# Stage B attention: regrouping the probability-times-value matmuls into a high pass and a low pass per head

A Trainium2 kernel in raw Bass, reviewed for correctness before it was run.

## The reference

~~~python
import numpy as np
import jax
import jax.numpy as jnp
def _softmax(x, axis=-1):
    return jax.nn.softmax(x, axis=axis)
def _gelu(x):
    return jax.nn.gelu(x, approximate=True)
def _silu(x):
    return jax.nn.silu(x)
def _sigmoid(x):
    return jax.nn.sigmoid(x)
def _layernorm(x, axis=-1, eps=1e-05):
    m = jnp.mean(x, axis=axis, keepdims=True)
    v = jnp.var(x, axis=axis, keepdims=True)
    return (x - m) / jnp.sqrt(v + eps)
def _scatter_add(tgt, idx, src, axis=0):
    return tgt.at[idx].add(src)
def _segment_sum(src, seg, n):
    return jax.ops.segment_sum(src, seg, n)
kernel_name = 'mk_sandwich_d1_jaxref_r4_06d1b7'
def setup_inputs(seed: int=0):
    np.random.seed(seed)
    _w = jnp.asarray
    def _L0_attn_setup():
        import jax, jax.numpy as jnp
        import numpy as np
        D_MODEL = 256
        D_STATE = 16
        D_CONV = 4
        EXPAND = 2
        D_INNER = D_MODEL * EXPAND
        B = 1
        L = 512
        key = jax.random.key(seed)
        ks = jax.random.split(key, 8)
        s = lambda k, shape, scale: jax.random.normal(k, shape, dtype=jnp.float32) * scale
        return {'x': jax.random.normal(ks[0], (B, L, D_MODEL), dtype=jnp.float32), 'in_proj_w': s(ks[1], (D_INNER * 2, D_MODEL), D_MODEL ** (-0.5)), 'conv_w': s(ks[2], (D_INNER, 1, D_CONV), D_CONV ** (-0.5)), 'conv_b': jnp.zeros((D_INNER,), jnp.float32), 'x_proj_w': s(ks[3], (2 * D_STATE + 1, D_INNER), D_INNER ** (-0.5)), 'dt_proj_w': s(ks[4], (D_INNER, 1), 1.0), 'dt_proj_b': jnp.zeros((D_INNER,), jnp.float32), 'A_log': jnp.log(jnp.broadcast_to(jnp.arange(1, D_STATE + 1, dtype=jnp.float32), (D_INNER, D_STATE))), 'D': jnp.ones((D_INNER,), jnp.float32), 'out_proj_w': s(ks[5], (D_MODEL, D_INNER), D_INNER ** (-0.5))}
    _L0_attn_in = _L0_attn_setup()
    def _L0_ffn_setup():
        import jax, jax.numpy as jnp
        import numpy as np
        D, H, P, E, K, F = (256, 16, 64, 8, 2, 1024)
        B, S = (2, 512)
        NROT = 32
        BASE = 10000.0
        EPS = 1e-05
        def _ln(x, g, b):
            m = jnp.mean(x, -1, keepdims=True)
            v = jnp.mean(jnp.square(x - m), -1, keepdims=True)
            return (x - m) * jax.lax.rsqrt(v + EPS) * g + b
        def _rope(x):
            xr, xp = (x[..., :NROT], x[..., NROT:])
            half = NROT // 2
            inv = BASE ** (-jnp.arange(half, dtype=jnp.float32) / half)
            ang = jnp.arange(x.shape[2], dtype=jnp.float32)[:, None] * inv[None, :]
            cos, sin = (jnp.cos(ang), jnp.sin(ang))
            x1, x2 = (xr[..., :half], xr[..., half:])
            xr = jnp.concatenate([x1 * cos - x2 * sin, x1 * sin + x2 * cos], -1)
            return jnp.concatenate([xr, xp], -1)
        def _gate(x, Wsel):
            s = jax.nn.sigmoid(jnp.einsum('bsd,hed->bhse', x, Wsel))
            _, idx = jax.lax.top_k(s, K)
            mask = jax.nn.one_hot(idx, E, dtype=s.dtype).sum(-2)
            return s * mask
        def _moe_attn(x, Wq, Wk, Wv, Wo, Wsel_v, Wsel_o):
            q = _rope(jnp.einsum('bsd,hdp->bhsp', x, Wq))
            k = _rope(jnp.einsum('bsd,hdp->bhsp', x, Wk))
            gv = _gate(x, Wsel_v)
            v = jnp.einsum('bsd,bhse,hedp->bhsp', x, gv, Wv)
            att = jax.nn.softmax(jnp.einsum('bhsp,bhtp->bhst', q, k) / np.sqrt(P), axis=-1)
            o = jnp.einsum('bhst,bhtp->bhsp', att, v)
            go = _gate(x, Wsel_o)
            return jnp.einsum('bhsp,bhse,hepd->bsd', o, go, Wo)
        key = jax.random.key(seed)
        ks = jax.random.split(key, 10)
        f = lambda k, sh: jax.random.normal(k, sh, jnp.float32) * 0.02
        return dict(src=jax.random.normal(ks[0], (B, S, D), jnp.float32), Wq=f(ks[1], (H, D, P)), Wk=f(ks[2], (H, D, P)), Wv=f(ks[3], (H, E, D, P)), Wo=f(ks[4], (H, E, P, D)), Wsel_v=f(ks[5], (H, E, D)), Wsel_o=f(ks[6], (H, E, D)), ln1_g=jnp.ones(D, jnp.float32), ln1_b=jnp.zeros(D, jnp.float32), ln2_g=jnp.ones(D, jnp.float32), ln2_b=jnp.zeros(D, jnp.float32), W1=f(ks[7], (D, F)), b1=jnp.zeros(F, jnp.float32), W2=f(ks[8], (F, D)), b2=jnp.zeros(D, jnp.float32))
    _L0_ffn_in = _L0_ffn_setup()
    _d = {'L0_attn_x': _L0_attn_in['x'], 'L0_attn_in_proj_w': _L0_attn_in['in_proj_w'], 'L0_attn_conv_w': _L0_attn_in['conv_w'], 'L0_attn_conv_b': _L0_attn_in['conv_b'], 'L0_attn_x_proj_w': _L0_attn_in['x_proj_w'], 'L0_attn_dt_proj_w': _L0_attn_in['dt_proj_w'], 'L0_attn_dt_proj_b': _L0_attn_in['dt_proj_b'], 'L0_attn_A_log': _L0_attn_in['A_log'], 'L0_attn_D': _L0_attn_in['D'], 'L0_attn_out_proj_w': _L0_attn_in['out_proj_w'], 'L0_ffn_Wq': _L0_ffn_in['Wq'], 'L0_ffn_Wk': _L0_ffn_in['Wk'], 'L0_ffn_Wv': _L0_ffn_in['Wv'], 'L0_ffn_Wo': _L0_ffn_in['Wo'], 'L0_ffn_Wsel_v': _L0_ffn_in['Wsel_v'], 'L0_ffn_Wsel_o': _L0_ffn_in['Wsel_o'], 'L0_ffn_ln1_g': _L0_ffn_in['ln1_g'], 'L0_ffn_ln1_b': _L0_ffn_in['ln1_b'], 'L0_ffn_ln2_g': _L0_ffn_in['ln2_g'], 'L0_ffn_ln2_b': _L0_ffn_in['ln2_b'], 'L0_ffn_W1': _L0_ffn_in['W1'], 'L0_ffn_b1': _L0_ffn_in['b1'], 'L0_ffn_W2': _L0_ffn_in['W2'], 'L0_ffn_b2': _L0_ffn_in['b2']}
    _x0 = _d['L0_attn_x']
    _d['L0_attn_x'] = jax.random.normal(jax.random.fold_in(jax.random.key(seed), 1), (8, 512, 256), dtype=_x0.dtype)
    del _x0
    return _d
def reference(L0_attn_x, L0_attn_in_proj_w, L0_attn_conv_w, L0_attn_conv_b, L0_attn_x_proj_w, L0_attn_dt_proj_w, L0_attn_dt_proj_b, L0_attn_A_log, L0_attn_D, L0_attn_out_proj_w, L0_ffn_Wq, L0_ffn_Wk, L0_ffn_Wv, L0_ffn_Wo, L0_ffn_Wsel_v, L0_ffn_Wsel_o, L0_ffn_ln1_g, L0_ffn_ln1_b, L0_ffn_ln2_g, L0_ffn_ln2_b, L0_ffn_W1, L0_ffn_b1, L0_ffn_W2, L0_ffn_b2):
    def _L0_attn_ref(x, in_proj_w, conv_w, conv_b, x_proj_w, dt_proj_w, dt_proj_b, A_log, D, out_proj_w):
        import jax, jax.numpy as jnp
        import numpy as np
        D_MODEL = 256
        D_STATE = 16
        D_CONV = 4
        EXPAND = 2
        D_INNER = D_MODEL * EXPAND
        B = 1
        L = 512
        Bb = x.shape[0]
        xz = x @ in_proj_w.T
        x_ssm, z = jnp.split(xz, 2, axis=-1)
        xt = jnp.swapaxes(x_ssm, 1, 2)
        xc = jax.lax.conv_general_dilated(xt, conv_w, window_strides=(1,), padding=[(D_CONV - 1, 0)], feature_group_count=D_INNER, dimension_numbers=('NCH', 'OIH', 'NCH'))
        xc = xc + conv_b[None, :, None]
        xc = jax.nn.silu(jnp.swapaxes(xc, 1, 2))
        A = -jnp.exp(A_log)
        xp = xc @ x_proj_w.T
        dt_r = xp[..., :1]
        Bv = xp[..., 1:1 + D_STATE]
        Cv = xp[..., 1 + D_STATE:]
        dt = jax.nn.softplus(dt_r @ dt_proj_w.T + dt_proj_b)
        dA = jnp.exp(dt[..., None] * A)
        dBx = dt[..., None] * Bv[:, :, None, :] * xc[..., None]
        def step(h, inps):
            dA_t, dBx_t, C_t = inps
            h = dA_t * h + dBx_t
            y = jnp.einsum('bdn,bn->bd', h, C_t)
            return (h, y)
        h0 = jnp.zeros((Bb, D_INNER, D_STATE), x.dtype)
        _, ys = jax.lax.scan(step, h0, (jnp.swapaxes(dA, 0, 1), jnp.swapaxes(dBx, 0, 1), jnp.swapaxes(Cv, 0, 1)))
        y = jnp.swapaxes(ys, 0, 1) + xc * D
        return y * jax.nn.silu(z) @ out_proj_w.T
    def _L0_ffn_ref(src, Wq, Wk, Wv, Wo, Wsel_v, Wsel_o, ln1_g, ln1_b, ln2_g, ln2_b, W1, b1, W2, b2):
        import jax, jax.numpy as jnp
        import numpy as np
        D, H, P, E, K, F = (256, 16, 64, 8, 2, 1024)
        B, S = (2, 512)
        NROT = 32
        BASE = 10000.0
        EPS = 1e-05
        def _ln(x, g, b):
            m = jnp.mean(x, -1, keepdims=True)
            v = jnp.mean(jnp.square(x - m), -1, keepdims=True)
            return (x - m) * jax.lax.rsqrt(v + EPS) * g + b
        def _rope(x):
            xr, xp = (x[..., :NROT], x[..., NROT:])
            half = NROT // 2
            inv = BASE ** (-jnp.arange(half, dtype=jnp.float32) / half)
            ang = jnp.arange(x.shape[2], dtype=jnp.float32)[:, None] * inv[None, :]
            cos, sin = (jnp.cos(ang), jnp.sin(ang))
            x1, x2 = (xr[..., :half], xr[..., half:])
            xr = jnp.concatenate([x1 * cos - x2 * sin, x1 * sin + x2 * cos], -1)
            return jnp.concatenate([xr, xp], -1)
        def _gate(x, Wsel):
            s = jax.nn.sigmoid(jnp.einsum('bsd,hed->bhse', x, Wsel))
            _, idx = jax.lax.top_k(s, K)
            mask = jax.nn.one_hot(idx, E, dtype=s.dtype).sum(-2)
            return s * mask
        def _moe_attn(x, Wq, Wk, Wv, Wo, Wsel_v, Wsel_o):
            q = _rope(jnp.einsum('bsd,hdp->bhsp', x, Wq))
            k = _rope(jnp.einsum('bsd,hdp->bhsp', x, Wk))
            gv = _gate(x, Wsel_v)
            v = jnp.einsum('bsd,bhse,hedp->bhsp', x, gv, Wv)
            att = jax.nn.softmax(jnp.einsum('bhsp,bhtp->bhst', q, k) / np.sqrt(P), axis=-1)
            o = jnp.einsum('bhst,bhtp->bhsp', att, v)
            go = _gate(x, Wsel_o)
            return jnp.einsum('bhsp,bhse,hepd->bsd', o, go, Wo)
        src2 = _moe_attn(src, Wq, Wk, Wv, Wo, Wsel_v, Wsel_o)
        src = src + src2
        src = _ln(src, ln1_g, ln1_b)
        src2 = jax.nn.relu(src @ W1 + b1) @ W2 + b2
        src = src + src2
        return _ln(src, ln2_g, ln2_b)
    x = L0_attn_x
    x = x + _layernorm(_L0_attn_ref(_layernorm(x, axis=-1), L0_attn_in_proj_w, L0_attn_conv_w, L0_attn_conv_b, L0_attn_x_proj_w, L0_attn_dt_proj_w, L0_attn_dt_proj_b, L0_attn_A_log, L0_attn_D, L0_attn_out_proj_w), axis=-1)
    x = x + _layernorm(_L0_ffn_ref(_layernorm(x, axis=-1), L0_ffn_Wq, L0_ffn_Wk, L0_ffn_Wv, L0_ffn_Wo, L0_ffn_Wsel_v, L0_ffn_Wsel_o, L0_ffn_ln1_g, L0_ffn_ln1_b, L0_ffn_ln2_g, L0_ffn_ln2_b, L0_ffn_W1, L0_ffn_b1, L0_ffn_W2, L0_ffn_b2), axis=-1)
    return x
_drawn_inputs = setup_inputs
def setup_inputs(seed=0):
    import zlib
    import numpy as np
    out = dict(_drawn_inputs(seed))
    spreads = {'L0_attn_conv_b': (0.0, 0.1),
     'L0_attn_dt_proj_b': (0.0, 0.1),
     'L0_attn_D': (1.0, 0.2),
     'L0_ffn_ln1_g': (1.0, 0.2),
     'L0_ffn_ln1_b': (0.0, 0.1),
     'L0_ffn_ln2_g': (1.0, 0.2),
     'L0_ffn_ln2_b': (0.0, 0.1),
     'L0_ffn_b1': (0.0, 0.487),
     'L0_ffn_b2': (0.0, 0.1)}
    factors = {'L0_ffn_Wq': 8.0,
     'L0_ffn_Wk': 8.0,
     'L0_ffn_Wv': 8.0,
     'L0_ffn_Wo': 8.0,
     'L0_ffn_Wsel_v': 8.0,
     'L0_ffn_Wsel_o': 8.0}
    for name, (base, spread) in spreads.items():
        noise = np.random.default_rng([zlib.crc32(name.encode()), seed]).standard_normal(out[name].shape)
        drawn = base * np.exp(spread * noise) if base else spread * noise
        out[name] = jnp.asarray(drawn.astype(out[name].dtype))
    for name, factor in factors.items():
        out[name] = (out[name] * factor).astype(out[name].dtype)
    return out
~~~

## The kernel before

This version passed the check below.

Parts that the change does not touch are left out, as marked.

~~~python
from contextlib import ExitStack
import numpy as np
import concourse.bass as bass
from concourse import mybir
F32, F32R = mybir.dt.float32, mybir.dt.float32r
ALU = mybir.AluOpType
ACT = mybir.ActivationFunctionType
AX = mybir.AxisListType
P = 128
NB, S, D = 8, 512, 256
TT = S // P
KD = D // P
DI = 512
CB = DI // P
NS = 16
TAPS = 4
XP = 2 * NS + 1
H, E, HP, F = 16, 8, 64, 1024
PAIRS = H // 2
EP = E // 2
FB = F // P
NROT, BASE = 32, 10000.0
EPS = 1e-5
G = 2 * H * E
GP = G // PAIRS
BLOCKS = 2 * EP
LOW_ROW = P // 2
Q_SCALE = HP ** -0.5
CREDIT = 1
class Norm:
    def __init__(self, ctx, nc, name, eps):
        sem = lambda what: ctx.enter_context(nc.semaphore(f"{name}_{what}"))
        buf = lambda what, n: ctx.enter_context(nc.sbuf_tensor(f"{name}_{what}b", [P, n], F32))
# ... lines 34 to 40 left out
    COMBINE = 6
# ... lines 42 to 83 left out
def stage_a(nc, d, const):
    with ExitStack() as ctx:
        def sb(name, shape, dtype=F32):
            return ctx.enter_context(nc.sbuf_tensor(name, shape, dtype))
        def sem(name):
            return ctx.enter_context(nc.semaphore(name))
        ps = ctx.enter_context(nc.psum_tensor("ps_a", [P, 8, S], F32))
        ident = const["ident"]
        B_BANK, C_BANK, TAIL, HEAD = 4, 5, (6, 3), (7, 2)
        FIRST_BANK = dict(xnT=(6, 7), x=(0, 1, 2, 3), conv=(4, 5, 6, 7), xp=(0,), dt=(1, 2, 3, 0), z=(6, 7, 6, 7))
# ... lines 94 to 115 left out
        OWN = CB // 2
# ... lines 117 to 143 left out
        Z = (12, 14)
        SOFT = CB + 2
# ... lines 146 to 237 left out
        def _(pe):
            def turn_input(b, first):
                pe.wait_ge(ln_x.out_done, b * TT + TT)
                for k in range(KD):
# ... lines 242 to 245 left out
                    mm.then_inc(xnT_psum, 1)
            def project_block(bank, block_of, done):
                for k in range(KD):
                    mm = pe.matmul(ps[:, bank, :], w_in[:, k, block_of * P:(block_of + 1) * P], xnT[:, k, :],
                                   start=(k == 0), stop=(k == KD - 1))
                mm.then_inc(done, 1)
# ... lines 252 to 280 left out
            def project_dt(b, m, first=False):
# ... lines 282 to 285 left out
                pe.matmul(ps[:, head_bank("dt", m, first), :], w_dt[:, m * P:(m + 1) * P], xp[:, :],
                          start=True, stop=True).then_inc(dt_psum, 1)
            def spread(bank, r, par, done):
                one = ident_r[0:XP, r:r + 1].to_broadcast([XP, P])
                pe.matmul(ps[:, bank, :], one, xp_high[par][:, :], start=True, stop=False)
                pe.matmul(ps[:, bank, :], one, xp_low[par][:, :], start=False, stop=True).then_inc(done, 1)
            def spread_b(b, n, par, first=False):
                if n == 0:
# ... lines 294 to 399 left out
        def _(act):
# ... lines 401 to 406 left out
            def keep_x(b, m, first=False):
                act.wait_ge(xs_psum, b * CB + m + 1)
                act.activation(work[:, m, :], ps[:, head_bank("x", m, first), :], ACT.Copy).then_inc(xs_done, 1)
            def silu_z(b, m, par, bank, unused=False):
                if m == 0 and not unused:
                    act.wait_ge(yz_done, b - 1)
                act.wait_ge(z_psum, b * CB + m + 1)
                act.activation(zs[par][:, m, :], ps[:, bank, :], ACT.Silu).then_inc(zs_done, 1)
            def silu_x(b, m, par, first=False):
                act.wait_ge(conv_psum, b * CB + m + 1)
                act.activation(xc[par][:, m, :], ps[:, head_bank("conv", m, first), :], ACT.Silu, bias=conv_b[:, m:m + 1]).then_inc(xc_done, 1)
            def keep_xp(b, par, first=False):
                act.wait_ge(xp_psum, b + 1)
                bank = ps[0:XP, head_bank("xp", 0, first), :]
                act.activation(xp_high[par][:, :], bank, ACT.Copy).then_inc(xp_done, 1)
                act.activation(xp[0:XP, :], bank, ACT.Copy).then_inc(xp_done, 1)
            def magnitudes(b, m, par, first=False):
                act.wait_ge(dt_psum, b * CB + m + 1)
                bank = ps[:, head_bank("dt", m, first), :]
                act.activation(work[:, m, :], bank, ACT.Abs).then_inc(soft_done, 1)
                act.activation(dt[par][:, m, :], bank, ACT.Relu).then_inc(relu_done, 1)
            def softplus_exp(b):
                act.wait_ge(soft_done, b * SOFT + CB)
# ... lines 430 to 648 left out
def stage_b(nc, d, const, acc):
    with ExitStack() as ctx:
        def sb(name, shape, dtype=F32):
            return ctx.enter_context(nc.sbuf_tensor(name, shape, dtype))
        def parts(name, shape):
            return [sb(f"{name}_{part}", shape, F32R) for part in ("high", "low")]
        def sem(name):
            return ctx.enter_context(nc.semaphore(name))
        ps = ctx.enter_context(nc.psum_tensor("ps_b", [P, 8, S], F32))
# ... lines 658 to 661 left out
        GROUPS = TT * GP // E
# ... lines 663 to 668 left out
        first_g = first[:, :].unsqueeze(1).to_broadcast([P, GROUPS, E])
        shapes = dict(wqk=[P, KD, 2, P], wv=[P, 2, KD, E * HP], wo=[P, 2, EP, D])
        w_in = {n: sb(n, s) for n, s in shapes.items()}
        w = {n: parts(n, s) for n, s in shapes.items()}
# ... lines 673 to 678 left out
        qk = parts("qk", [P, 2, S])
        vg = sb("vg", [P, TT, E, HP])
        v4 = qk_full[:, :, :].rearrange("p a s -> p (a s)").rearrange("p (t e n) -> p t e n", t=TT, e=E // 2)
        oT, aside = sb("oT", [P, S]), qk_full[:, 1, :]
        v2 = sb("v2", [P, TT, E // 4, HP])
        v = sb("v", [P, 2, TT, HP])
        vv = sb("vv", [P, 2, TT, 3 * HP], F32R)
        negmax = sb("negmax", [P, TT, 2])
        total = sb("total", [P, 2, TT])
# ... lines 688 to 691 left out
        RING = 4
        probT = parts("probT", [P, RING, S])
        og = prob[0]
        rot = prob[1]
# ... lines 696 to 703 left out
        v_psum, vg_done, vsum_done = sem("v_psum"), sem("vg_done"), sem("vsum_done")
        v_high, v_low = sem("v_high"), sem("v_low")
        s_psum, max_done, exp_done = sem("s_psum"), sem("max_done"), sem("exp_done")
        pT_psum, pT_high, pT_low, pv_psum = sem("pT_psum"), sem("pT_high"), sem("pT_low"), sem("pv_psum")
        gate_step, gT_psum, gT_high, gT_low = sem("gate_step"), sem("gT_psum"), sem("gT_high"), sem("gT_low")
        part_moved, oT_done, spread_psum, og_done = sem("part_moved"), sem("oT_done"), sem("spread_psum"), sem("og_done")
        oT_high, oT_low0, oT_low1 = sem("oT_high_done"), sem("oT_low0_done"), sem("oT_low1_done")
        e_psum, out_psum, acc_done = sem("e_psum"), sem("out_psum"), sem("acc_done")
        N = BLOCKS
        VSUM = 2 * 2 * 3
        GATE = 3
        TOPS, RANK = 4, 13
        RAW, OUT = 0, 6
        PAIR_BANK = (4, 6, 4, 6)
        SPREAD_BANK = (6, 2, 4, 2)
        ATTEND_BANK = (4, 5)
        GT_BANK = 6
        HALVES = list(range(NROT // 2, NROT)) + list(range(NROT // 2))
# ... lines 722 to 750 left out
            sp.dma_start(first[:, :], d["first"]).then_inc(scores_loaded, 16)
            load_scores(0)
            load_weights(0)
            for n, t in (("cos", cos), ("sin", sin)):
                sp.dma_start(t[:, :, :], d[n]).then_inc(tables_loaded, 16)
            with sp.Fori(0, PAIRS - 1) as j:
                pair(j, True)
            pair(PAIRS - 1, False)
        def turns(eng, start, batch, pair_start=None):
            def pair(j, more):
                if pair_start:
                    pair_start(j)
                with eng.Fori(0, NB - 1) as b:
                    batch(j * NB + b, j, b, True, False)
                batch(j * NB + (NB - 1), j, NB - 1, False, more)
            start()
            with eng.Fori(0, PAIRS - 1) as j:
                pair(j, True)
            pair(PAIRS - 1, False)
        @block.gpsimd
        def _(pool):
            def low_x(it):
                pool.wait_ge(xT_high, it + 1)
                pool.tensor_tensor(xT[1][:, :, :], xT_in[:, :, :], xT[0][:, :, :].bitcast(F32), ALU.subtract).then_inc(xT_low, 1)
            def low_wqk(j):
                pool.wait_ge(w_high["wqk"], j + 1)
                pool.tensor_tensor(wqk[1][:], w_in["wqk"][:], wqk[0][:].bitcast(F32), ALU.subtract).then_inc(w_low["wqk"], 1)
            def low_half(j, n, h):
                pool.wait_ge(w_high[n], j * 2 + h + 1)
                pool.tensor_tensor(w[n][1][:, h], w_in[n][:, h], w[n][0][:, h].bitcast(F32), ALU.subtract).then_inc(w_low[n], 1)
            def sum_values(it, h, half):
                at = slice(2 * half, 2 * half + 2)
                step = CREDIT + it * VSUM + h * 6 + half * 3
                pool.wait_ge(vg_done, it * 4 + h * 2 + half + 1)
                pool.tensor_tensor(v4[:, at, :, :], vg[:, at, 0:4, :], vg[:, at, 4:8, :], ALU.add).then_inc(vsum_done, 1)
                pool.wait_ge(vsum_done, step + 1)
                pool.tensor_tensor(v2[:, at, :, :], v4[:, at, 0:2, :], v4[:, at, 2:4, :], ALU.add).then_inc(vsum_done, 1)
                pool.wait_ge(vsum_done, step + 2)
                pool.tensor_tensor(v[:, h, at, :], v2[:, at, 0, :], v2[:, at, 1, :], ALU.add).then_inc(vsum_done, 1)
            def low_values(it, h):
                pool.wait_ge(v_high, it * 2 + h + 1)
                pool.tensor_tensor(vv[:, h, :, 0:HP], v[:, h, :, :], vv[:, h, :, HP:2 * HP].bitcast(F32), ALU.subtract).then_inc(v_low, 1)
            def low_outputs(it, e):
                pool.wait_ge(oT_high, it * N + e + 1)
                pool.tensor_tensor(ogT[1][:, e, :], og[:, e, :], ogT[0][:, e, :].bitcast(F32), ALU.subtract).then_inc(oT_low0, 1)
            def above(it, step, k, src):
                pool.wait_ge(top_done, CREDIT + it * TOPS + k + 1)
                pool.sem_inc(held, 1)
                pool.tensor_tensor(far[:, :, :], src, each(top), ALU.subtract).then_inc(rank_step, 1)
                pool.wait_ge(rank_step, step + 1)
                pool.sem_inc(held, 1)
                pool.tensor_scalar(hit[:, :, :], far[:, :, :], 0.0, None, ALU.is_ge).then_inc(rank_step, 1)
                pool.wait_ge(rank_step, step + 2)
                pool.tensor_tensor(rank[:, :, :], hit[:, :, :], first_g, ALU.mult).then_inc(rank_step, 1)
            def first_above(it, step, k):
                pool.wait_ge(top_done, CREDIT + it * TOPS + k + 1)
                pool.tensor_tensor(far[:, :, :], rank[:, :, :], each(top_first), ALU.subtract).then_inc(rank_step, 1)
                pool.wait_ge(rank_step, step + 1)
                pool.sem_inc(held, 1)
            def rank_one(it, b):
                above(it, CREDIT + it * RANK, 0, grouped(scores_in[:, bass.ds(b * TT, TT), :]))
            def rank_two(it, b):
                step = CREDIT + it * RANK + 3
                first_above(it, step, 1)
                pool.tensor_scalar(picked[:, :, :], far[:, :, :], 0.0, None, ALU.is_ge).then_inc(rank_step, 1)
                pool.wait_ge(rank_step, step + 2)
                pool.sem_inc(held, 1)
                pool.tensor_scalar(hit[:, :, :], picked[:, :, :], -2.0, None, ALU.mult).then_inc(rank_step, 1)
                pool.wait_ge(rank_step, step + 3)
                pool.sem_inc(held, 1)
                pool.tensor_tensor(left[:, :, :], hit[:, :, :], grouped(scores_in[:, bass.ds(b * TT, TT), :]), ALU.add).then_inc(rank_step, 1)
            def rank_three(it):
                above(it, CREDIT + it * RANK + 7, 2, left[:, :, :])
            def rank_four(it, b):
                step = CREDIT + it * RANK + 10
                first_above(it, step, 3)
                pool.tensor_scalar(hit[:, :, :], far[:, :, :], 0.0, None, ALU.is_ge).then_inc(rank_step, 1)
                pool.wait_ge(rank_step, step + 2)
                pool.tensor_tensor(picked[:, :, :], picked[:, :, :], hit[:, :, :], ALU.add).then_inc(rank_step, 1)
                pool.wait_ge(rank_step, step + 3)
                pool.wait_ge(gate_step, CREDIT + it * GATE)
                pool.sem_inc(held, 1)
                pool.tensor_tensor(grouped(gates[:, :, :]), picked[:, :, :], grouped(scores_in[:, bass.ds(b * TT, TT), :]), ALU.mult).then_inc(gates_done, 1)
            def start():
                rank_one(0, 0)
                rank_two(0, 0)
                rank_three(0)
                rank_four(0, 0)
                low_wqk(0)
                low_half(0, "wv", 0)
                low_half(0, "wv", 1)
            def pair_start(j):
                low_half(j, "wo", 0)
                low_half(j, "wo", 1)
            def batch(it, j, b, more, more_pairs):
                pool.wait_ge(qk_low, it + 1)
                coming, ahead = more or more_pairs, b + 1 if more else 0
                sum_values(it, 0, 0)
                if more_pairs:
                    low_wqk(j + 1)
                sum_values(it, 0, 1)
                low_values(it, 0)
                sum_values(it, 1, 0)
                sum_values(it, 1, 1)
                low_values(it, 1)
                low_x(it + 1)
                if coming:
                    rank_one(it + 1, ahead)
                for e in range(EP):
                    low_outputs(it, e)
                if coming:
                    rank_two(it + 1, ahead)
                if more_pairs:
                    low_half(j + 1, "wv", 0)
                    low_half(j + 1, "wv", 1)
                if coming:
                    rank_three(it + 1)
                    rank_four(it + 1, ahead)
            pool.memset(out_gate[:, :, :], 0.0).then_inc(zero_done, 1)
            pool.memset(vv[:, :, :, 2 * HP:3 * HP].bitcast(F32), 0.0).then_inc(zero_done, 1)
            low_x(0)
            pool.dma_start(acc[:, :, :, :], d["xT"].rearrange("b p k s -> p b k s")).then_inc(acc_loaded, 16)
            turns(pool, start, batch, pair_start)
        @block.tensor
        def _(pe):
            def product(out, left, right, start, stop):
                pe.matmul(out, left(0), right(0), start=start, stop=False)
                pe.matmul(out, left(0), right(1), start=False, stop=False)
                return pe.matmul(out, left(1), right(0), start=False, stop=stop)
            def project_raw(it, r):
                if r == 0:
                    pe.wait_ge(xT_low, CREDIT + it + 1)
                for c in range(KD):
                    mm = product(ps[:, RAW + r, :], lambda u: wqk[u][:, c, r, :], lambda u: xT[u][:, c, :], c == 0, c == KD - 1)
                mm.then_inc(raw_psum, 1)
            def values(it, h, t):
                p = 2 * h + t // 2
                if t % 2 == 0 and p == 1:
                    pe.wait_ge(acc_done, CREDIT + it)
                elif t % 2 == 0 and p >= 2:
                    pe.wait_ge(vg_done, it * 4 + p - 1)
                for c in range(KD):
                    mm = product(ps[:, PAIR_BANK[p] + t % 2, :], lambda u: xT[u][:, c, t * P:(t + 1) * P], lambda u: wv[u][:, h, c, :],
                                 c == 0, c == KD - 1)
                mm.then_inc(v_psum, 1)
            def scores(it, t):
                if t == 0:
                    pe.wait_ge(qk_low, it + 1)
                elif t >= 2:
                    pe.wait_ge(exp_done, it * 2 * TT + 2 * t - 2)
                for n, (u, w) in enumerate(((0, 0), (0, 1), (1, 0))):
                    for h in range(2):
                        rows = slice(h * HP, (h + 1) * HP)
                        mm = pe.matmul(ps[:, score_bank(t) + h, :], qk[u][rows, 0, t * P:(t + 1) * P], qk[w][rows, 1, :], start=(n == 0), stop=(n == 2))
                        if n == 2:
                            mm.then_inc(s_psum, 1)
            def turn_probabilities(it, n):
                h, c = divmod(n, TT)
                if n in (0, 3):
                    pe.wait_ge(exp_done, it * 2 * TT + (7 if n == 0 else 8))
                elif n >= 4:
                    pe.wait_ge(pT_low, it * N + n - 3)
                for t in range(TT):
                    mm = pe.transpose(ps[:, c, t * P:(t + 1) * P], prob[h][:, t, c * P:(c + 1) * P], ident[:, :])
                mm.then_inc(pT_psum, 1)
            def turn_gates(it):
                pe.wait_ge(gate_step, CREDIT + it * GATE + GATE)
                for t in range(TT):
                    mm = pe.transpose(ps[:, GT_BANK, t * P:(t + 1) * P], out_gate[:, t, :], ident[:, :])
                mm.then_inc(gT_psum, 1)
            def attend(it, h, c):
                if c == 0:
                    pe.wait_ge(v_low, it * 2 + h + 1)
                n = h * TT + c
                pe.wait_ge(pT_low, it * N + n + 1)
                bank = ATTEND_BANK[h]
                pe.matmul(ps[:, bank, :], vv[:, h, c, 0:2 * HP], probT[0][:, n % RING, :], start=(c == 0), stop=False)
                pe.matmul(ps[:, bank, :], vv[:, h, c, HP:3 * HP], probT[1][:, n % RING, :], start=False, stop=(c == TT - 1)).then_inc(pv_psum, 1)
            def spread_gates(it, p):
                if p == 0:
                    pe.wait_ge(gT_low, it + 1)
                elif p == 2:
                    pe.wait_ge(oT_done, it * 2 + 2)
                elif p == 3:
                    pe.wait_ge(og_done, CREDIT + it * EP + 2)
                for n in (2 * p, 2 * p + 1):
                    pe.matmul(ps[:, SPREAD_BANK[p] + n % 2, :], spread[:, n, :], gT[:, :], start=True, stop=True).then_inc(spread_psum, 1)
            def project(it, j, n):
                h, e = divmod(n, EP)
                if n == 0:
                    pe.wait_ge(w_low["wo"], j * 2 + 2)
                    pe.wait_ge(og_done, CREDIT + it * EP + 1)
                pe.wait_ge((oT_low0, oT_low1)[h], it * EP + e + 1)
                for c in range(KD):
                    mm = product(ps[:, OUT + c, :], lambda u: wo[u][:, h, e, c * P:(c + 1) * P], lambda u: ogT[u][:, e, :],
                                 n == 0, n == N - 1)
                    if n == N - 1:
                        mm.then_inc(out_psum, 1)
                if n < N - 1:
                    mm.then_inc(e_psum, 1)
            def start():
                pe.wait_ge(w_low["wqk"], 1)
                project_raw(0, 0)
                project_raw(0, 1)
            def batch(it, j, b, more, more_pairs):
                pe.wait_ge(w_low["wv"], j * 2 + 2)
                values(it, 0, 0)
                values(it, 0, 1)
                scores(it, 0)
                scores(it, 1)
                values(it, 0, 2)
                values(it, 0, 3)
                values(it, 1, 0)
                scores(it, 2)
                scores(it, 3)
                values(it, 1, 1)
                values(it, 1, 2)
                values(it, 1, 3)
                for n in range(TT):
                    turn_probabilities(it, n)
                for c in range(TT):
                    attend(it, 0, c)
                for n in range(TT, N):
                    turn_probabilities(it, n)
                turn_gates(it)
                for c in range(TT):
                    attend(it, 1, c)
                spread_gates(it, 0)
                spread_gates(it, 1)
                if more or more_pairs:
                    if more_pairs:
                        pe.wait_ge(w_low["wqk"], j + 2)
                    project_raw(it + 1, 0)
                spread_gates(it, 2)
                if more or more_pairs:
                    project_raw(it + 1, 1)
                spread_gates(it, 3)
                for n in range(N):
                    project(it, j, n)
            pe.wait_ge(consts_done, 1)
            pe.wait_ge(zero_done, 2)
            turns(pe, start, batch)
        @block.scalar
        def _(act):
            def high_x(it):
                act.wait_ge(xT_loaded, it * 16 + 16)
                act.wait_ge(v_psum, CREDIT + it * 2 * TT)
                act.activation(xT[0][:, :, :], xT_in[:, :, :], ACT.Copy).then_inc(xT_high, 1)
            def high_wqk(j, used):
                act.wait_ge(w_loaded["wqk"], j * 16 + 16)
                if used is not None:
                    act.wait_ge(raw_psum, used)
                act.activation(wqk[0][:], w_in["wqk"][:], ACT.Copy).then_inc(w_high["wqk"], 1)
            def high_half(j, n, h):
                act.wait_ge(w_loaded[n], j * 16 + 16)
                act.activation(w[n][0][:, h], w_in[n][:, h], ACT.Copy).then_inc(w_high[n], 1)
            def high_qk(it):
                act.wait_ge(qk_done, it + 1)
                act.wait_ge(s_psum, CREDIT + it * 2 * TT)
                act.activation(qk[0][:, :, :], qk_full[:, :, :], ACT.Copy).then_inc(qk_high, 1)
            def exps(it, t):
                act.wait_ge(max_done, it * TT + t + 1)
                for h in range(2):
                    act.activation(prob[h][:, t, :], ps[:, score_bank(t) + h, :], ACT.Exp, bias=negmax[:, t, h:h + 1],
                                   accum_out=total[:, h, t:t + 1]).then_inc(exp_done, 1)
            def high_values(it, h):
                act.wait_ge(vsum_done, CREDIT + it * VSUM + h * 6 + 6)
                act.activation(vv[:, h, :, HP:2 * HP], v[:, h, :, :], ACT.Copy).then_inc(v_high, 1)
            def high_probabilities(it, n):
                act.wait_ge(pT_psum, it * N + n + 1)
                if n >= RING:
                    act.wait_ge(pv_psum, it * N + n - RING + 1)
                act.activation(probT[0][:, n % RING, :], ps[:, n % TT, :], ACT.Copy).then_inc(pT_high, 1)
            def high_gates(it):
                act.wait_ge(gT_psum, it + 1)
                act.activation(gT[:, :], ps[:, GT_BANK, :], ACT.Copy).then_inc(gT_high, 1)
            def move_part(it, h):
                act.wait_ge(pv_psum, it * N + h * TT + TT)
                act.wait_ge(oT_done, it * 2 + h)
                here, other = slice(h * HP, (h + 1) * HP), slice((1 - h) * HP, (2 - h) * HP)
                act.activation(aside[here, :], ps[other, ATTEND_BANK[h], :], ACT.Copy).then_inc(part_moved, 1)
            def high_outputs(it, n):
                h, e = divmod(n, EP)
                act.wait_ge(og_done, CREDIT + it * EP + n // 2 + 1)
                if n == 0:
                    act.wait_ge(out_psum, CREDIT + it * KD)
                elif n >= EP:
                    act.wait_ge(e_psum, it * (N - 1) + n - EP + 1)
                gated = ps[:, SPREAD_BANK[n // 2] + n % 2, :] if h else og[:, e, :]
                act.activation(ogT[0][:, e, :], gated, ACT.Copy).then_inc(oT_high, 1)
            def start():
                act.preload_act_table_set("natural_log_exp_and_others")
                high_wqk(0, None)
                high_half(0, "wv", 0)
                high_half(0, "wv", 1)
                high_qk(0)
            def pair_start(j):
                act.wait_ge(out_psum, CREDIT + j * NB * KD)
                high_half(j, "wo", 0)
                high_half(j, "wo", 1)
            def batch(it, j, b, more, more_pairs):
                if more_pairs:
                    high_wqk(j + 1, it * 2 + 2)
                exps(it, 0)
                exps(it, 1)
                exps(it, 2)
                high_values(it, 0)
                exps(it, 3)
                for n in range(TT):
                    high_probabilities(it, n)
                high_x(it + 1)
                high_values(it, 1)
                move_part(it, 0)
                for n in range(TT, N):
                    high_probabilities(it, n)
                high_gates(it)
                move_part(it, 1)
                high_outputs(it, 0)
                high_outputs(it, 1)
                high_outputs(it, 2)
                high_outputs(it, 3)
                if more_pairs:
                    high_half(j + 1, "wv", 0)
                    high_half(j + 1, "wv", 1)
                for n in range(EP, N):
                    high_outputs(it, n)
                if more or more_pairs:
                    high_qk(it + 1)
            act.wait_ge(consts_loaded, 16)
            act.activation(spread[:, :, :].rearrange("p b m -> p (b m)"), vg[:, 0:2, :, :].rearrange("p t e n -> p (t e n)"),
                           ACT.Copy).then_inc(consts_done, 1)
            high_x(0)
            turns(act, start, batch, pair_start)
        @block.vector
        def _(dve):
            def turn_raw(it):
                dve.wait_ge(raw_psum, it * 2 + 2)
                dve.tensor_tensor(rot[:, 2:4, :], ps[:, RAW:RAW + 2, :], sin[:, :, :], ALU.mult).then_inc(rot_done, 1)
                dve.wait_ge(rot_done, it * 3 + 1)
                dve.tensor_tensor(rot[:, 0:2, :], ps[:, RAW:RAW + 2, :], cos[:, :, :], ALU.mult).then_inc(rot_done, 1)
            def swap_halves(it):
                turned = rot[:, 2:4, :].rearrange("p a s -> p (a s)")
                dve.stream_shuffle(turned, turned, HALVES).then_inc(rot_done, 1)
            def rotate(it):
                dve.wait_ge(vsum_done, CREDIT + it * VSUM)
                dve.wait_ge(oT_done, it * 2)
                dve.wait_ge(rot_done, it * 3 + 3)
                dve.tensor_tensor(qk_full[:, :, :], rot[:, 0:2, :], rot[:, 2:4, :], ALU.add).then_inc(qk_done, 1)
            def low_qk(it):
                dve.wait_ge(qk_high, it + 1)
                dve.tensor_tensor(qk[1][:, :, :], qk_full[:, :, :], qk[0][:, :, :].bitcast(F32), ALU.subtract).then_inc(qk_low, 1)
            def gate_values(it, j, b, p):
                h, at = p // 2, 2 * (p % 2)
                if p == 0:
                    dve.wait_ge(gates_done, it + 1)
                dve.wait_ge(vsum_done, CREDIT + it * VSUM + (at // 2 * 3 + 1 if h else 0))
                dve.wait_ge(v_psum, CREDIT + it * 2 * TT + 2 * p + 2)
                dve.tensor_tensor(vg[:, at:at + 2, :, :], ps[:, PAIR_BANK[p]:PAIR_BANK[p] + 2, :].rearrange("p t (e n) -> p t e n", e=E),
                                  gates[:, at:at + 2, h * E:(h + 1) * E].unsqueeze(3).to_broadcast([P, 2, E, HP]),
                                  ALU.mult).then_inc(vg_done, 1)
            def maxima(it, t):
                dve.wait_ge(s_psum, CREDIT + it * 2 * TT + t * 2 + 2)
                dve.tensor_reduce(negmax[:, t, :], ps[:, score_bank(t):score_bank(t) + 2, :], AX.X, ALU.max, negate=True).then_inc(max_done, 1)
            def output_gates(it):
                dve.wait_ge(exp_done, it * 2 * TT + 2 * TT)
                dve.reciprocal(share[:, :, :], total[:, :, :]).then_inc(gate_step, 1)
                dve.wait_ge(gate_step, CREDIT + it * GATE + 1)
                for at in (0, LOW_ROW):
                    dve.tensor_tensor(out_gate[:, :, at:at + 2 * E].rearrange("p t (h e) -> p t h e", h=2),
                                      gates[:, :, 2 * E:4 * E].rearrange("p t (h e) -> p t h e", h=2),
                                      share[:, :, :].rearrange("p h t -> p t h").unsqueeze(3).to_broadcast([P, TT, 2, E]),
                                      ALU.mult).then_inc(gate_step, 1)
            def low_probabilities(it, n):
                dve.wait_ge(pT_high, it * N + n + 1)
                dve.tensor_tensor(probT[1][:, n % RING, :], ps[:, n % TT, :], probT[0][:, n % RING, :].bitcast(F32),
                                  ALU.subtract).then_inc(pT_low, 1)
            def low_gates(it):
                dve.wait_ge(gT_high, it + 1)
                rows = slice(LOW_ROW, LOW_ROW + 2 * E)
                low = gT[rows, :]
                dve.tensor_tensor(low, ps[rows, GT_BANK, :], low.bitcast(F32), ALU.subtract).then_inc(gT_low, 1)
            def add_parts(it, h):
                here = slice(h * HP, (h + 1) * HP)
                dve.wait_ge(part_moved, it * 2 + h + 1)
                dve.wait_ge(og_done, CREDIT + it * EP)
                dve.tensor_tensor(oT[here, :], ps[here, ATTEND_BANK[h], :], aside[here, :], ALU.add).then_inc(oT_done, 1)
            def gate_outputs(it, p):
                h, e = p // 2, 2 * (p % 2)
                banks = ps[:, SPREAD_BANK[p]:SPREAD_BANK[p] + 2, :]
                if p == 0:
                    dve.wait_ge(oT_done, it * 2 + 2)
                dve.wait_ge(spread_psum, it * N + 2 * p + 2)
                dve.tensor_tensor(banks if h else og[:, e:e + 2, :], oT[:, :].unsqueeze(1).to_broadcast([P, 2, S]), banks,
                                  ALU.mult).then_inc(og_done, 1)
            def low_outputs(it, e):
                n = EP + e
                dve.wait_ge(oT_high, it * N + n + 1)
# ... lines 1148 to 1217 left out
def stage_c(nc, d, const, acc):
    with ExitStack() as ctx:
        def sb(name, shape, dtype=F32):
            return ctx.enter_context(nc.sbuf_tensor(name, shape, dtype))
        def parts(name, shape):
            return [sb(f"{name}_{part}", shape, F32R) for part in ("high", "low")]
        def sem(name):
            return ctx.enter_context(nc.semaphore(name))
        ps = ctx.enter_context(nc.psum_tensor("ps_c", [P, 8, S], F32))
# ... lines 1227 to 1251 left out
        block = ctx.enter_context(nc.Block())
        def half(bank, t):
            return ps[:, bank + t // 2, (t % 2) * D:(t % 2 + 1) * D]
        def rows(v):
            return v[:, :].unsqueeze(1).to_broadcast([P, TT, D])
# ... lines 1257 to 1477 left out
def layout(inputs):
# ... lines 1479 to 1495 left out
    out["first"] = np.tile(np.arange(E, 0, -1, dtype=np.float32), (P, 1))
# ... lines 1497 to 1499 left out
    out["w_sel"] = rows(sel.T, KD)
    wqk = np.stack([f["Wq"], f["Wk"]]).reshape(2, PAIRS, 2, KD, P, HP).transpose(1, 4, 3, 0, 2, 5)
    out["wqk"] = np.ascontiguousarray(wqk).reshape(PAIRS, P, KD, 2, P)
    wv = f["Wv"].reshape(PAIRS, 2, E, KD, P, HP).transpose(0, 4, 1, 3, 2, 5)
    out["wv"] = np.ascontiguousarray(wv).reshape(PAIRS, P, 2, KD, E * HP)
    wo = f["Wo"].reshape(PAIRS, 2, 2, EP, HP, D).transpose(0, 1, 4, 2, 3, 5).reshape(PAIRS, P, 2, EP, D)
    out["wo"] = np.ascontiguousarray(wo)
    half = NROT // 2
    inv = np.float32(BASE) ** (-np.arange(half, dtype=np.float32) / np.float32(half))
    ang = np.arange(S, dtype=np.float32)[:, None] * inv[None, :]
    cos, sin = np.cos(ang).T.astype(np.float32), np.sin(ang).T.astype(np.float32)
    flat = np.ones((HP - NROT, S), np.float32)
    for name, parts in (("cos", (cos, cos, flat)), ("sin", (-sin, sin, 0 * flat))):
        table = np.tile(np.concatenate(parts), (2, 1))
        if name == "sin":
            table = table[np.concatenate([np.arange(half, NROT), np.arange(half), np.arange(NROT, HP)])[None, :] + HP * np.arange(2)[:, None]].reshape(P, S)
        out[name] = np.stack([table * np.float32(Q_SCALE), table], axis=1)
    row = np.arange(E)[:, None] + np.arange(P)[None, :] // HP * E
    takes = (np.arange(2 * E)[:, None, None] == row[None]).astype(np.float32).reshape(2 * E, BLOCKS * P)
    spread = np.zeros((P, BLOCKS * P), np.float32)
# ... lines 1520 to 1525 left out
def program(nc, d):
    d["xT"] = nc.dram_tensor("xT_scratch", (NB, P, KD, S), F32, kind="Internal").ap()
    d["x1"] = nc.dram_tensor("x1_scratch", (NB, S, D), F32, kind="Internal").ap()
    d["scores"] = nc.dram_tensor("scores_scratch", (PAIRS, P, NB, TT, GP), F32, kind="Internal").ap()
    with nc.sbuf_tensor("ident", [P, P], F32) as ident:
        const = {"ident": ident}
        stage_a(nc, d, const)
        with nc.sbuf_tensor("acc", [P, NB, KD, S], F32) as acc:
            stage_b(nc, d, const, acc)
            stage_c(nc, d, const, acc)
def kernel(**inputs):
# ... lines 1537 to 1540 left out
    d = {n[3:]: nc.dram_tensor(n, v.shape, mybir.dt.from_np(v.dtype), kind="ExternalInput").ap() for n, v in arrays.items()}
    d["out"] = nc.dram_tensor("out_0", (NB, S, D), F32, kind="ExternalOutput").ap()
# ... lines 1543 to 1546 left out
~~~

## The change

The attention product in stage B splits each float32 operand into high and low parts and accumulates both products in one PSUM bank per head. The change issues the four high-part matmuls of a head first, each as soon as ScalarE has published its high probabilities (`pT_high`). The four low-part matmuls follow, each waiting for VectorE's remainder (`pT_low`). TensorE can then work on the high products while VectorE is still forming the remainders, with the same sum and the same `pv_psum` count.

~~~diff
--- before.py
+++ after.py
@@ -917,16 +917,17 @@
                 pe.wait_ge(gate_step, CREDIT + it * GATE + GATE)
                 for t in range(TT):
                     mm = pe.transpose(ps[:, GT_BANK, t * P:(t + 1) * P], out_gate[:, t, :], ident[:, :])
                 mm.then_inc(gT_psum, 1)
-            def attend(it, h, c):
-                if c == 0:
-                    pe.wait_ge(v_low, it * 2 + h + 1)
-                n = h * TT + c
-                pe.wait_ge(pT_low, it * N + n + 1)
+            def attend(it, h):
+                pe.wait_ge(v_low, it * 2 + h + 1)
                 bank = ATTEND_BANK[h]
-                pe.matmul(ps[:, bank, :], vv[:, h, c, 0:2 * HP], probT[0][:, n % RING, :], start=(c == 0), stop=False)
-                pe.matmul(ps[:, bank, :], vv[:, h, c, HP:3 * HP], probT[1][:, n % RING, :], start=False, stop=(c == TT - 1)).then_inc(pv_psum, 1)
+                for c in range(TT):
+                    pe.wait_ge(pT_high, it * N + h * TT + c + 1)
+                    pe.matmul(ps[:, bank, :], vv[:, h, c, 0:2 * HP], probT[0][:, c % RING, :], start=(c == 0), stop=False)
+                for c in range(TT):
+                    pe.wait_ge(pT_low, it * N + h * TT + c + 1)
+                    pe.matmul(ps[:, bank, :], vv[:, h, c, HP:3 * HP], probT[1][:, c % RING, :], start=False, stop=(c == TT - 1)).then_inc(pv_psum, 1)
             def spread_gates(it, p):
                 if p == 0:
                     pe.wait_ge(gT_low, it + 1)
                 elif p == 2:
@@ -967,15 +968,13 @@
                 values(it, 1, 2)
                 values(it, 1, 3)
                 for n in range(TT):
                     turn_probabilities(it, n)
-                for c in range(TT):
-                    attend(it, 0, c)
+                attend(it, 0)
                 for n in range(TT, N):
                     turn_probabilities(it, n)
                 turn_gates(it)
-                for c in range(TT):
-                    attend(it, 1, c)
+                attend(it, 1)
                 spread_gates(it, 0)
                 spread_gates(it, 1)
                 if more or more_pairs:
                     if more_pairs:
~~~

## The check

The check is the build for the chip, then a run in the instruction-level simulator with its race detector on. The run must end, and the outputs must be finite and agree with the reference within bounds. The ways it can end:

A. it passes
B. a data race: two accesses to the same memory (SBUF, PSUM or DRAM) that nothing orders, a PSUM bank conflict among them
C. a semaphore race: a wait that different increments can meet, or an increment or clear that is not ordered with a wait and can change what the wait sees
D. deadlock or hang: instructions wait on each other for ever, whether the build finds the cycle, the simulator stops, or the run times out
E. NaN or inf turns up in an output or on the way
F. wrong values: finite, but they differ from the reference by more than the check allows
G. a read of memory that was never written or still holds another tile's data, or an access out of bounds
H. the build refuses the kernel: no space, an operand or instruction that the hardware rules do not allow, or a check of the builder such as low-precision accumulation
I. the chip stops the program with an error

## The review, before the run

**Arithmetic and indices.** `RING` equals `TT` (both 4), so `c % RING` equals the old `n % RING` for both heads. The bank still receives four products of `vv[..., 0:2*HP]` with `probT[0]` and four of `vv[..., HP:3*HP]` with `probT[1]`. `start` is set only on the first high matmul and `stop` only on the last low one. No other group opens in that bank in between. Only the float32 addition order changes, which is harmless.

**Counts.** `pv_psum` still rises by 4 per head and 8 per `it`. `move_part` waits for `it*N + h*TT + TT`, which is the last low matmul. `pT_high` has a single producer, ScalarE in order, and the new thresholds `it*N + h*TT + c + 1` match `high_probabilities`.

**probT reuse.** `high_probabilities(it, n>=4)` waits for `pv_psum >= it*N + n - 3`. That increment comes from low matmul `c = n-4`, which follows every high matmul of head 0 on TensorE. It has also waited for `pT_low`, so VectorE's read of `probT[0]` is over. Reuse in the next trip is ordered through `pT_psum`, which TensorE raises after `attend(it, 1)`. Safe.

**vv.** `v_low >= it*2+h+1` implies `v_high`, so both halves are written; the zero third is covered by `zero_done`. Safe.

**Deadlock.** `attend(it, 0)` needs high and low probabilities 0..3. Those need only transposes already issued. Head 1's high probabilities need `pv_psum` from head 0, which is complete by then. No cycle.

**PSUM banks 0..3.** `turn_probabilities(n>=4)` keeps its own wait on `pT_low`. Safe.

**Bank 4, the weak place.** `ATTEND_BANK[0]` is 4, and `PAIR_BANK[2]` is also 4. VectorE's `gate_values(it, j, b, 2)` therefore reads banks 4 and 5 of the same trip before the attention product overwrites bank 4. What orders that read before the first high matmul?

- `v_low >= it*2+1` covers head 0 only. It follows from `vg_done` at `it*4+2`, that is p = 0 and 1. The p = 2 read raises `vg_done` to `it*4+3`, which is first awaited by `sum_values(it, 1, 0)`, after `low_values(it, 0)` on the pool queue.
- `values` for p = 3 waits only for `it*4+2`.
- `pT_high` comes from ScalarE. Behind it stand `pT_psum`, `exp_done` and, through `exps(it, 3)`, `max_done` from `maxima(it, 3)`.

The old code waited for `pT_low` before the first write. VectorE raises `pT_low`, so program order there could place the p = 2 read ahead of it. That edge is now missing for the high matmuls of head 0.

It survives only if VectorE issues `gate_values(..., 2)` before `maxima(it, 3)`. The VectorE batch order is not shown. TensorE issues `scores(it, 3)` before `values(it, 1, 1)`, and the p = 2 read needs `v_psum` through `values(it, 1, 1)`. A queue mirroring this runs maxima(3) first and gate(2) after it. Nothing then orders the VectorE read of bank 4 against the TensorE write.

Timing probably keeps them apart, since two exps, transposes and a copy intervene. A race detector asks for an ordering, not for luck. The Trainium skill's PSUM page says two engines on the same bank and quadrant must be kept apart by synchronisation, because the hardware does not arbitrate. A wait for `vg_done >= it*4+3` ahead of the first high matmul would close it.

**Bank 5 (head 1).** TensorE has passed `pT_low` for 0..3 in `attend(it, 0)`, and `v_low >= it*2+2` implies all four `vg_done`. Safe.

**Least trust:** the first high matmul of `attend(it, 0)` into bank 4.

A 0.31, B 0.61, C 0.01, D 0.02, E 0.01, F 0.02, G 0.01, H 0.01, I 0.00

Forecast: B

## The result

The version failed with a data race.

~~~text
PsumBankConflict: PSUM bank conflict (core 0): PE WRITE(ps_b) and the earlier DVE READ(ps_b) both use PSUM bank 4, partitions 0-31, and nothing orders them: the earlier instruction is DVE instruction #899 and engine PE is only synchronized with DVE instructions through #898. Two engines may not access one 2048-byte PSUM bank within the same 32-partition quadrant at the same time, reads included and whether or not their bytes overlap (here partitions 0-127 on DVE and 0-127 on PE): the bank is one single-ported RAM per partition and the hardware does not arbitrate. On trn2 the NEFF runs to completion and NRT reports TRAINIUM_NC_ERROR_TYPE_PSUM_COLLISION (NRT_EXEC_COMPLETED_WITH_ERR, code 1004), a colliding read can return corrupted data and a colliding Activation or DVE write is mostly dropped; measured for every pairing of a PE write, an Activation read or write and a DVE read or write in one block, clean across quadrants and across banks. Order the two with a semaphore wait, or put them on different banks. (neuron-cc's scheduler fences such pairs, in a pass concourse does not run; Tile serializes the accesses to each PSUM bank.)
Prior Instruction I-6839 : DVE TensorTensor wait:S[v_psum]>=R[DVE_tmp_6827] out=[dt.float32@vg_set:[[2048, 128], [1, 1024]]] in=[dt.float32@ps_b_set+2048:[[4096, 128], [1, 1024]], dt.float32@gates_set+8:[[128, 128], [32, 2], [1, 8], [0, 64]]] op=AluOpType.mult  update:S[vg_done]++1
Current Instruction I-5217 :  PE Matmult wait:S[pT_high]>=R[PE_tmp_5214] out=[dt.float32@ps_b_set+2048:[[4096, 128], [1, 512]]] in=[dt.float32r@probT_high_set:[[2048, 128], [1, 512]], dt.float32r@vv_set:[[1536, 128], [1, 128]]] start_tensor_calc=True stop_tensor_calc=False tile_size=(128, 128) tile_position=(0, 0) 
~~~

## The repair

A later version passed the same check. Against the failing version:

~~~diff
--- before.py
+++ after.py
@@ -914,18 +914,19 @@
                     mm = pe.transpose(ps[:, c, t * P:(t + 1) * P], prob[h][:, t, c * P:(c + 1) * P], ident[:, :])
                 mm.then_inc(pT_psum, 1)
             def turn_gates(it):
                 pe.wait_ge(gate_step, CREDIT + it * GATE + GATE)
                 for t in range(TT):
                     mm = pe.transpose(ps[:, GT_BANK, t * P:(t + 1) * P], out_gate[:, t, :], ident[:, :])
                 mm.then_inc(gT_psum, 1)
             def attend(it, h):
                 pe.wait_ge(v_low, it * 2 + h + 1)
+                pe.wait_ge(vg_done, it * 4 + 3)
                 bank = ATTEND_BANK[h]
                 for c in range(TT):
                     pe.wait_ge(pT_high, it * N + h * TT + c + 1)
                     pe.matmul(ps[:, bank, :], vv[:, h, c, 0:2 * HP], probT[0][:, c % RING, :], start=(c == 0), stop=False)
                 for c in range(TT):
                     pe.wait_ge(pT_low, it * N + h * TT + c + 1)
                     pe.matmul(ps[:, bank, :], vv[:, h, c, HP:3 * HP], probT[1][:, c % RING, :], start=False, stop=(c == TT - 1)).then_inc(pv_psum, 1)
             def spread_gates(it, p):
                 if p == 0:
~~~

## Why

The fault is the changed wait in front of the first high matmul of `attend(it, 0)`:

`pe.wait_ge(pT_high, it * N + h * TT + c + 1)`

It replaced a wait on `pT_low`, a semaphore that VectorE raises, with one that ScalarE raises. The old wait protected the probability operand. It also told TensorE that VectorE had passed an earlier read of the same PSUM bank.

**The two accesses.** `ATTEND_BANK = (4, 5)` gives head 0 bank 4. `PAIR_BANK = (4, 6, 4, 6)` makes `gate_values(it, j, b, 2)` read banks 4 and 5.

The message fits both. The VectorE input is `ps_b_set+2048`, 1024 elements; a bank holds 512 fp32, so these are banks 4 and 5. The other input, `gates_set+8`, is `h * E` with h = 1, and the output starts at element 0 of `vg`, so `at` = 0. Together they give p = 2. The TensorE instruction writes the same offset, reads `vv` and `probT_high` from offset 0, has `start_tensor_calc=True` and waits on `pT_high`. It is the high matmul with h = 0, c = 0.

**What TensorE knew of VectorE.**
- In `values`, the waits for p = 2 and p = 3 are `vg_done` at `it*4+1` and `it*4+2`.
- `v_low >= it*2+1` comes from GpSimd after `sum_values(it, 0, 0)` and `sum_values(it, 0, 1)`, so it reaches back to `vg_done = it*4+2`.
- `pT_high` comes from ScalarE. Behind it stand the transposes and `exps(it, 3)`, which reaches back to `maxima(it, 3)`.

The p = 2 read raises `vg_done` to `it*4+3`, and nothing on that list asks for it. The message agrees: the read is DVE instruction #899, and PE is synchronized only through #898. Since `maxima(it, 3)` is covered, it must lie at or before #898, ahead of the p = 2 read in VectorE's order. Which instruction #898 is, the message does not say.

In the old code the wait was `pe.wait_ge(pT_low, it * N + n + 1)` before the first matmul. That version passed, which fits `low_probabilities(it, 0)` following the p = 2 read on VectorE. The lines that would show this are left out.

**The repair.** One line does the work: `pe.wait_ge(vg_done, it * 4 + 3)`. `gate_values` raises `vg_done` once per p, four times per `it`, and the semaphore starts without credit. The value `it*4+3` is therefore exactly the completion of the p = 2 read. This is a real ordering of the bank's reader before its next writer, so it cures the race and does not merely silence the check.

It adds no cycle. The p = 2 read waits for `v_psum` up to the sixth `values` call, `values(it, 1, 1)`, which TensorE issues before `attend`. It also waits for one GpSimd add, which does not depend on `attend`. The later version passed.

For h = 1 the new wait is redundant. `v_low >= it*2+2` already requires `sum_values(it, 1, 1)`, which waits for `vg_done = it*4+4`.

The split into two loops puts the `pT_low` wait behind the first write of bank 4, but with the new wait the split is sound. The `c % RING` indexing and the place of `pv_psum` have nothing to do with the fault. The repair keeps all three.

**Not settled.** The evidence does not give the loop trip of the report, or whether the two accesses would overlap in time.

## On a chip

It can do harm: the Trainium skill's page "PSUM — Partial Sum Buffer" says the hardware does not arbitrate a TensorE write against a VectorE read of one bank and quadrant, that the run ends with status 1004 and that colliding reads mostly return wrong data. Even without a same-cycle collision, the code lets the matmul overwrite value products that VectorE has not yet read and gated. Whether the two really meet in time on a chip is not shown.

## The review in hindsight

The review was right in letter, bank, instruction pair and mechanism. The deciding step was to ask who else uses bank 4 and then list what each remaining wait proves about VectorE. It found that `v_low` reaches only `it*4+2` and that `pT_high` reaches only `maxima(it, 3)`, while the p = 2 read is `it*4+3`. It also saw that the removed `pT_low` wait could have carried this order by VectorE's program order.

The VectorE batch is not printed, and the review marked its order as a condition. It inferred from TensorE's order that `maxima(it, 3)` precedes the p = 2 read, and the tool's message bears this out.

The wait it proposed, `vg_done >= it*4+3` ahead of the first high matmul, is the line the repair adds.

One small weakness is "Timing probably keeps them apart": nothing shown measures that, and the forecast did not need it.

## What to carry to other kernels

When a wait is exchanged for one on an earlier stage, list every order the old wait carried, including those that came only from the signalling engine's program order. For each PSUM bank that the moved instruction writes, find the last earlier access, read or write, by each other engine, in the same trip or an earlier one, and count the exact semaphore value that access raises. If no remaining wait reaches that value, directly or through another engine, add a wait on that access's own semaphore. Cover the whole bank and quadrant, because two engines may not use them at once even for different bytes.
